# A change to a kernel

A Trainium2 kernel in Tile for eight cores. Each change is traced through the code before it is run; then its result is given, and at the end why.

## The inputs

From the reference program:

~~~python
kernel_name = 'mk_xattn_ffn_d1_seqx_r4_cc21e9'
~~~

The reference program's inputs, by name, type and shape, before any split over the cores:

~~~text
x: bfloat16 [32, 128, 1024]
ctx_4096: bfloat16 [32, 128, 1024]
L0_xattn_Wq: bfloat16 [128, 128]
L0_xattn_bq: bfloat16 [128]
L0_xattn_Wk: bfloat16 [128, 128]
L0_xattn_bk: bfloat16 [128]
L0_xattn_Wv: bfloat16 [128, 128]
L0_xattn_bv: bfloat16 [128]
L0_xattn_Wo: bfloat16 [128, 128]
L0_xattn_bo: bfloat16 [128]
L0_ffn_gate_w: bfloat16 [8, 1024]
L0_ffn_lora_A: bfloat16 [8, 64, 1024]
L0_ffn_lora_B: bfloat16 [8, 1024, 64]
~~~

## The kernel

This version passes the check below.

~~~python
import numpy as np
import ml_dtypes
import concourse.bass as bass
import concourse.tile as tile
from concourse import mybir
from concourse.kernels.custom_comms.operand import DstId, remote_transfer
from concourse.libnrt import (
    PhysicalAddress,
    get_dma_mask_from_physical,
    logical_to_physical_core_id,
)
BF = mybir.dt.bfloat16
F32 = mybir.dt.float32
ALU = mybir.AluOpType
ACTF = mybir.ActivationFunctionType
AX = mybir.AxisListType
NB = 4
T = 1024
EPS = 1e-5
def input_shard_spec():
    return {
        "x": (("core_a", "core_b", "hbm"), None, None),
        "ctx_4096": (("core_a", "core_b", "hbm"), None, None),
        "L0_ffn_lora_A": (None, None, ("core_a", "core_b", "hbm")),
        "L0_ffn_lora_B": (None, ("core_a", "core_b", "hbm"), None),
        "L0_ffn_gate_w": (None, ("core_a", "core_b", "hbm")),
    }
def _consts():
    p = np.arange(128)
    ident = np.eye(128, dtype=np.float32)
    i = (p % 32)[:, None]
    k = np.arange(16)[None, :]
    late = np.where((k <= i - 1) & (k >= i - 16), 0.0, -1e30)
    early = np.where(i < 16, np.where(k >= i, 0.0, -1e30), np.where(k <= i - 17, 0.0, -1e30))
    heads = (p[:, None] // 16 == p[None, :] // 16).astype(np.float32)
    padm = np.zeros((128, 2, 128), np.float32)
    padm[0, 0] = np.where((p % 8 == 0) & (p // 8 < 8), -1.0, 0.0)
    padm[0, 1] = np.where((p % 8 == 0) & (p // 8 >= 8), -1.0, 0.0)
    return np.concatenate([ident, early, late, heads, padm.reshape(128, 256)], axis=1).astype(ml_dtypes.bfloat16)
def _arm_route(arm):
    rank = arm.logical % 8
    first = logical_to_physical_core_id(arm.logical - rank, arm.node_id_4, trn_type="TRN2")
    to = PhysicalAddress.from_phys(first, node_id=arm.node_id_4)
    mask = get_dma_mask_from_physical(arm.pa.phys, first) if rank else 0
    return rank, to, mask
def kernel(tc, ins, outs):
    nc = tc.nc
    x, ctx, out = ins["x"], ins["ctx_4096"], outs[0]
    cdram = nc.inline_tensor(_consts(), name="kconsts")
    ALLC = [list(range(8))]
    ET = mybir.EngineType
    PE, SP, POOL, ACT, DVE = ET.PE, ET.SP, ET.Pool, ET.Activation, ET.DVE
    with (
        tc.sbuf_pool(name="const", bufs=1) as cp,
        tc.sbuf_pool(name="work", bufs=2) as wk,
        tc.sbuf_pool(name="small", bufs=3) as sm,
        tc.psum_pool(name="psS", bufs=2) as psS,
        tc.psum_pool(name="psT", bufs=2) as psT,
        tc.psum_pool(name="psA", bufs=1) as psA,
        tc.psum_pool(name="psB", bufs=1) as psB,
        tc.psum_pool(name="psP", bufs=1) as psP,
        tc.psum_pool(name="psF", bufs=1) as psF,
    ):
        nc.scalar.preload_act_table_set("natural_log_exp_and_others")
        def bank(pool):
            names = {id(psA): "pa", id(psB): "pb", id(psP): "pp", id(psF): "pf", id(psT): "pt", id(psS): "S"}
            return pool.tile([128, 512], F32, name=names[id(pool)])
        def bank_bf(pool):
            return bank(pool)[:].bitcast(BF).rearrange("p (i d) -> p i d", d=128)
        cst = cp.tile([128, 128 + 32 + 128 + 256], BF, name="cst")
        ident = cst[:, 0:128]
        mask = cst[:, 128:160].rearrange("p (s k) -> p s k", s=2)
        heads = cst[:, 160:288]
        padm = cst[:, 288:544].rearrange("p (n t) -> p n t", n=2)
        w_nat = cp.tile([128, 4, 128], BF, name="w_nat")
        wT = cp.tile([128, 4, 128], BF, name="wT")
        xs = [cp.tile([128, T], BF, name=f"x{b}") for b in range(NB)]
        cs = [cp.tile([128, 1152], BF, name=f"c{b}") for b in range(NB)]
        bcol = cp.tile([128, 4], BF, name="bcol")
        bvb = cp.tile([128, 128], BF, name="bvb")
        a_nat = cp.tile([128, 4, 128], BF, name="a_nat")
        b_nat = cp.tile([128, 8, 64], BF, name="b_nat")
        g_nat = cp.tile([8, 128], BF, name="g_nat")
        kbd = [cp.tile([128, 8, 1040], BF, name=f"kbd{i}") for i in range(2)]
        vbd = [cp.tile([128, 8, 3, 8, 48], BF, name=f"vbd{i}") for i in range(2)]
        qlo = [cp.tile([128, 32, 32], BF, name=f"qlo{i}") for i in range(2)]
        qhi = [cp.tile([128, 32, 32], BF, name=f"qhi{i}") for i in range(2)]
        fmine = cp.tile([128, 1032], BF, name="fmine")
        fw = cp.tile([128, 8, 1032], BF, name="fw")
        zcol = cp.tile([128, 1], F32, name="zcol")
        epsc = cp.tile([128, 1], F32, name="epsc")
        bq4 = cp.tile([128, 1], F32, name="bq4")
        bkf = cp.tile([128, 1], F32, name="bkf")
        bof = cp.tile([128, 1], F32, name="bof")
        def load_w(n, w):
            nc.sync.dma_start(out=w_nat[:, n, :], in_=ins["L0_xattn_" + w][:, :])
        def load_b(n, w):
            nc.sync.dma_start(out=bcol[:, n:n + 1], in_=ins["L0_xattn_" + w][:].rearrange("(p o) -> p o", o=1))
        def load_c(b):
            nc.sync.dma_start(out=cs[b][:, 8:1032], in_=ctx[b])
        def load_x(b):
            nc.sync.dma_start(out=xs[b][:], in_=x[b])
        def load_ffn():
            nc.sync.dma_start(out=a_nat[:], in_=ins["L0_ffn_lora_A"][:, :, :].flatten_outer_dims().rearrange("(p c) d -> p c d", c=4))
            nc.sync.dma_start(out=b_nat[:], in_=ins["L0_ffn_lora_B"][:, :, :].rearrange("e p r -> p e r"))
            nc.sync.dma_start(out=g_nat[:], in_=ins["L0_ffn_gate_w"][:, :])
        def kflat(i, h):
            return kbd[i][:, h, :].bitcast(F32)
        def vflat(i, k):
            return vbd[i][:, k].rearrange("p b c d -> p (b c d)").bitcast(F32)
        def pads(b):
            nc.vector.memset(cs[b][:, 0:8], 0.0)
            nc.vector.memset(cs[b][:, 1032:1152], 0.0)
        def transpose_w(n, pool, eng):
            p = bank_bf(pool)
            nc.tensor.transpose(p[:, 0, :], w_nat[:, n, :], ident)
            (nc.scalar.copy if eng == "act" else nc.vector.tensor_copy)(wT[:, n, :], p[:, 0, :])
        def ln_stats(st, src, hf):
            nc.vector.bn_stats(st[:, hf, :], src[:, 512 * hf:512 * (hf + 1)])
        def ln_moments(st):
            mv = sm.tile([128, 2], F32, name="mv")
            nc.vector.bn_aggr(mv[:], st[:])
            return mv
        def ln_scale(mv):
            lv = sm.tile([128, 1], F32, name="lv")
            nc.scalar.activation(lv[:], mv[:, 1:2], ACTF.Ln, bias=epsc[:, 0:1])
            rstd = sm.tile([128, 1], F32, name="rstd")
            nc.scalar.activation(rstd[:], lv[:], ACTF.Exp, scale=-0.5)
            return mv, rstd
        def ln_apply(dst, src, scale):
            mv, rstd = scale
            nc.vector.tensor_scalar(dst, src, mv[:, 0:1], rstd[:, 0:1], op0=ALU.subtract, op1=ALU.mult)
        class Batch:
            def __init__(self, b):
                self.b = b
                self.kb, self.vb, self.ql, self.qh = kbd[b % 2], vbd[b % 2], qlo[b % 2], qhi[b % 2]
                self.xt, self.ct = xs[b], cs[b]
            def ln1a(self):
                st = sm.tile([128, 2, 6], F32, name="stats")
                for hf in range(2):
                    ln_stats(st, self.xt, hf)
                self.mv1 = ln_moments(st)
            def ln1s(self):
                self.sc1 = ln_scale(self.mv1)
            def ln1b(self):
                self.xn = wk.tile([128, T], BF, name="xn")
                ln_apply(self.xn[:], self.xt[:], self.sc1)
            def perm(self):
                self.cperm = wk.tile([128, 9, 16, 8], BF, name="cperm")
                nc.gpsimd.tensor_copy(self.cperm[:], self.ct[:].rearrange("c (g b k) -> c g k b", b=8, k=16))
            def K(self, hf, pool=None):
                if hf == 0:
                    self.ks = wk.tile([128, T], BF, name="ks")
                pk = bank(pool or psP)
                nc.tensor.matmul(pk[:], wT[:, 0, :], self.ct[:, 8 + 512 * hf:8 + 512 * (hf + 1)], start=True, stop=True)
                nc.scalar.activation(self.ks[:, 512 * hf:512 * (hf + 1)], pk[:], ACTF.Identity, bias=bkf[:, 0:1])
            def kdma(self, *engs):
                for h in range(8):
                    engs[h % len(engs)].dma_start(out=self.kb[16 * h:16 * h + 16, h, 8:1032], in_=self.ks[16 * h:16 * h + 16, :])
            def V(self, gt, pool=None):
                if gt == 0:
                    self.vt = wk.tile([128, 3, 8, 16, 3], BF, name="vt")
                pv = bank(pool or psP)
                for g in range(3):
                    G = 3 * gt + g
                    edge = G in (0, 8)
                    nc.tensor.matmul(
                        pv[:, 128 * g:128 * (g + 1)],
                        self.cperm[:, G].rearrange("c k b -> c (k b)"),
                        wT[:, 1, :], start=True, stop=not edge)
                    if edge:
                        nc.tensor.matmul(pv[:, 128 * g:128 * (g + 1)], padm[:, G // 8, :], bvb[:],
                                         start=False, stop=True)
                nc.scalar.copy(
                    self.vt[:, gt, :, :, :].rearrange("p h d g -> p g (h d)"),
                    pv[:, 0:384].rearrange("p (g n) -> p g n", g=3))
            def vdma(self, eng):
                for h in range(8):
                    eng.dma_start(
                        out=self.vb[16 * h:16 * h + 16, :, :, h, :],
                        in_=self.vt[:, :, h, :, :].rearrange("p t d g -> p t (d g)"))
            def Q(self, hf, pool=None):
                if hf == 0:
                    self.qs = wk.tile([128, 32, 32], BF, name="qs")
                pq = bank(pool or psP)
                nc.tensor.matmul(pq[:], wT[:, 2, :], self.xn[:, 512 * hf:512 * (hf + 1)], start=True, stop=True)
                nc.scalar.activation(self.qs[:, 16 * hf:16 * (hf + 1), :].rearrange("p a b -> p (a b)"), pq[:],
                                     ACTF.Identity, bias=bq4[:, 0:1], scale=0.25)
            def qhalves(self, hf, eng):
                w = slice(16 * hf, 16 * (hf + 1))
                eng.tensor_copy(self.ql[:, w, 0:16], self.qs[:, w, 0:16])
                eng.tensor_copy(self.qh[:, w, 16:32], self.qs[:, w, 16:32])
            def S(self, qt):
                if qt == 0:
                    self.at = wk.tile([128, 2, T], BF, name="at")
                    self.E = {}
                    self.SS = {}
                S = self.SS[qt] = bank(psS)[:].rearrange("p (s g n) -> p s g n", s=2, g=2)
                nc.tensor.matmul(
                    S.rearrange("p s g n -> p s (g n)").rearrange("p s (m k) -> p s m k", k=16), ident,
                    mask.unsqueeze(2).broadcast_to([128, 2, 16, 16]),
                    start=True, stop=False, skip_group_check=True)
                for g in range(2):
                    for i in range(3):
                        for jj in range(4):
                            j = 8 * qt + 4 * g + jj
                            s, q_, blk = ((0, self.ql, 2 * j), (0, self.qh, 2 * j + 2), (1, self.qs, 2 * j + 1))[i]
                            nc.tensor.matmul(
                                S[32 * jj:32 * jj + 32, s, g, :].rearrange("p (h k) -> p h k", k=16),
                                q_[:, j, :], self.kb[:, :, 16 * blk:16 * blk + 16],
                                start=False, stop=False, skip_group_check=True,
                                tile_position=(0, 32 * jj))
                self.nm = sm.tile([128, 16], BF, name="nm")
                nc.vector.tensor_reduce(
                    self.nm[:], S.rearrange("p s g (h k) -> p (g h) s k", k=16), axis=AX.XY, op=ALU.max, negate=True)
            def N(self, qt):
                S = self.SS[qt]
                nc.tensor.matmul(
                    S.rearrange("p s g (h k) -> p s (g h) k", k=16), ident,
                    self.nm[:].unsqueeze(1).unsqueeze(3).broadcast_to([128, 2, 16, 16]),
                    start=False, stop=True, skip_group_check=True)
                E = self.E[qt] = wk.tile([128, 2, 2, 128], BF, name="E")
                nc.scalar.activation(E[:], S, ACTF.Exp)
            def X(self, qt):
                pt = bank_bf(psT)
                for s in range(2):
                    for g in range(2):
                        nc.tensor.transpose(pt[:, 2 * s + g, :], self.E[qt][:, s, g, :], ident)
                nc.vector.tensor_copy(
                    self.at[:, :, 256 * qt:256 * (qt + 1)].rearrange("p s (g q) -> p s g q", g=2),
                    pt[:, 0:4, :].rearrange("p (s g) q -> p s g q", s=2))
            def Z(self, hf):
                self.pz = pz = bank(psB)
                for s in range(2):
                    nc.tensor.matmul(pz[:], heads, self.at[:, s, 512 * hf:512 * (hf + 1)], start=(s == 0), stop=(s == 1))
            def A(self, hf):
                pz = self.pz
                lz = wk.tile([128, 512], F32, name="lz")
                nc.scalar.activation(lz[:], pz[:], ACTF.Ln)
                rz = wk.tile([128, 512], BF, name="rz")
                nc.scalar.activation(rz[:], lz[:], ACTF.Exp, scale=-1.0)
                pa = bank(psA)
                def av(blk, s, q0, q1, start=False, stop=False):
                    G, bb = blk // 8, blk % 8
                    nc.tensor.matmul(
                        pa[:, q0 - 512 * hf:q1 - 512 * hf],
                        self.vb[:, bb, G // 3, :, :].rearrange("p h (d g) -> p (h d) g", g=3)[:, :, G % 3],
                        self.at[:, s, q0:q1], start=start, stop=stop, skip_group_check=True)
                for jj in range(16):
                    j = 16 * hf + jj
                    av(2 * j + 1, 1, 32 * j, 32 * j + 32, start=(jj == 0))
                for jj in range(17):
                    j = 16 * hf + jj
                    lo, hi = max(32 * j - 16, 512 * hf), min(32 * j + 16, 512 * (hf + 1))
                    av(2 * j, 0, lo, hi, stop=(jj == 16))
                self.ao = wk.tile([128, 512], BF, name="ao")
                nc.vector.tensor_tensor(self.ao[:], pa[:], rz[:], op=ALU.mult)
            def O(self, hf):
                if hf == 0:
                    self.x2 = wk.tile([128, T], BF, name="x2")
                    self.st2 = sm.tile([128, 2, 6], F32, name="stats")
                po = bank(psB)
                nc.tensor.matmul(po[:], wT[:, 3, :], self.ao[:], start=True, stop=True)
                c = slice(512 * hf, 512 * (hf + 1))
                nc.vector.scalar_tensor_tensor(self.x2[:, c], po[:], bof[:, 0:1], self.xt[:, c], op0=ALU.add, op1=ALU.add)
                ln_stats(self.st2, self.x2, hf)
                if hf == 1:
                    self.mv2 = ln_moments(self.st2)
            def O1(self):
                self.sc2 = ln_scale(self.mv2)
            def O2(self):
                self.x2n = wk.tile([128, T], BF, name="x2n")
                ln_apply(self.x2n[:], self.x2[:], self.sc2)
            def FT(self):
                self.x2nT = wk.tile([128, 8, 128], BF, name="x2nT")
                pt = bank_bf(psT)
                for i in range(8):
                    nc.tensor.transpose(pt[:, i, :], self.x2n[:, 128 * i:128 * (i + 1)], ident)
                nc.scalar.copy(self.x2nT[:], pt)
            def FG(self):
                pl = bank(psF)
                for i in range(8):
                    nc.tensor.matmul(pl[:, 0:8], self.x2nT[:, i, :], fw[:, i, 1024:1032], start=(i == 0), stop=(i == 7))
                lg = sm.tile([128, 8], F32, name="lg")
                nc.vector.tensor_copy(lg[:], pl[:, 0:8])
                top = sm.tile([128, 8], F32, name="top")
                nc.vector.max(top[:], lg[:])
                nt = sm.tile([128, 1], F32, name="nt")
                nc.vector.tensor_scalar(nt[:], top[:, 0:1], -1.0, None, op0=ALU.mult)
                ex = sm.tile([128, 8], F32, name="ex")
                nc.scalar.activation(ex[:], lg[:], ACTF.Exp, bias=nt[:, 0:1])
                self.route = lg, top, ex
            def FG2(self):
                lg, top, ex = self.route
                sel = sm.tile([128, 8], F32, name="sel")
                ssum = sm.tile([128, 1], F32, name="ssum")
                nc.vector.scalar_tensor_tensor(sel[:], lg[:], top[:, 1:2], ex[:], op0=ALU.is_ge, op1=ALU.mult, accum_out=ssum[:])
                rs = sm.tile([128, 1], F32, name="rs")
                nc.vector.reciprocal(rs[:], ssum[:])
                self.wx = wk.tile([128, 8, 16], BF, name="wx")
                nc.scalar.mul(self.wx[:], sel[:].unsqueeze(2).broadcast_to([128, 8, 16]), rs[:, 0:1])
            def FH(self, part):
                if part == 0:
                    self.ph = bank(psF)
                for c in (0, 1) if part == 0 else (2, 3):
                    for i in range(8):
                        nc.tensor.matmul(self.ph[:, 128 * c:128 * (c + 1)], fw[:, i, 128 * c:128 * (c + 1)],
                                         self.x2nT[:, i, :], start=(i == 0), stop=(i == 7))
            def FW(self):
                pw = bank(psT)
                nc.tensor.matmul(pw[:, 0:128], self.wx[:].rearrange("p e r -> p (e r)"), ident, start=True, stop=True)
                self.wf = wf = wk.tile([128, 128], BF, name="wf")
                nc.scalar.copy(wf[:], pw[:, 0:128])
            def FW2(self):
                wf = self.wf
                self.hw = wk.tile([128, 4, 128], BF, name="hw")
                nc.vector.tensor_tensor(self.hw[:], self.ph[:].rearrange("p (c t) -> p c t", c=4),
                                        wf[:].unsqueeze(1).broadcast_to([128, 4, 128]), op=ALU.mult)
            def FY(self, hf, pool=None):
                py = bank(pool or psF)
                for c in range(4):
                    nc.tensor.matmul(py[:], self.hw[:, c, :], fw[:, 4 * hf:4 * hf + 4, 512 + 128 * c:640 + 128 * c],
                                     start=(c == 0), stop=(c == 3))
                c = slice(512 * hf, 512 * (hf + 1))
                nc.vector.tensor_tensor(self.xt[:, c], py[:], self.x2[:, c], op=ALU.add)
        def ffn_weights():
            pt = bank_bf(psT)
            bflat = b_nat[:].rearrange("p e r -> p (e r)").rearrange("p (q c) -> p q c", c=4)
            for c in range(4):
                nc.tensor.transpose(pt[:, c, :], a_nat[:, c, :], ident)
            for c in range(4):
                nc.tensor.transpose(pt[:, 4 + c, :], bflat[:, :, c], ident)
            nc.vector.tensor_copy(fmine[:, 0:1024], pt.rearrange("p i d -> p (i d)"))
            pt2 = bank_bf(psF)
            nc.tensor.transpose(pt2[:, 0, 0:8], g_nat[:], cst[0:8, 0:8])
            nc.vector.tensor_copy(fmine[:, 1024:1032], pt2[:, 0, 0:8])
            cc.remote_dma_broadcast_einops(fw[:], fmine[:], remote_sem=cc.sems[0], repeat="R p f -> S p R f")
            cc.wait_inc(cc.sems[0], 16, acquire=[fw[:]])
        out4 = out[:, :, :].rearrange("(r n) p f -> n r p f", n=NB)
        widths = [T] * (NB - 1) + [T // 2] * 2
        bufs = [nc.dram_tensor(f"recv{i}", [7, 128, w], BF) for i, w in enumerate(widths)]
        cols = [(b, 0, T) for b in range(NB - 1)] + [(NB - 1, 0, T // 2), (NB - 1, T // 2, T)]
        def deliver(send=(), store=()):
            for arm in tc.SwitchCoreId([POOL, SP], n=256):
                rank, to, mask = _arm_route(arm)
                if rank:
                    for i in send:
                        b, lo, hi = cols[i]
                        cc.remote_dma_fused([remote_transfer(
                            dst_ids=[DstId(rid=to.rid, pnc=to.pnc)], dma_engine_mask=mask,
                            remote_sem=cc.sems[1 + i].sem, src=xs[b][:, lo:hi], dst=bufs[i][rank - 1])])
                else:
                    for i in store:
                        b, lo, hi = cols[i]
                        nc.sync.dma_start(out=out4[b, 0][:, lo:hi], in_=xs[b][:, lo:hi])
                        cc.wait_inc(cc.sems[1 + i], 3 * 16 + 4 * 8, acquire=[bufs[i][:, :, :]])
                        nc.sync.dma_start(out=out4[b, 1:8][:, :, lo:hi], in_=bufs[i][:, :, :])
        with (
            tc.collective(replica_groups=ALLC, shared_outs=[fw[:]] + [t[:, :, :] for t in bufs],
                          sems=1 + len(bufs)) as cc,
            tc.manual_schedule(engines={PE, SP, POOL, ACT, DVE}),
        ):
            B = [Batch(b) for b in range(NB)]
            load_c(0)
            load_w(0, "Wk")
            nc.sync.dma_start(out=cst[:], in_=cdram[:, :])
            load_b(0, "bk")
            load_x(0)
            load_w(1, "Wv")
            load_w(2, "Wq")
            load_b(2, "bq")
            nc.sync.dma_start(out=bvb[:], in_=ins["L0_xattn_bv"][:].rearrange("(o f) -> o f", o=1).broadcast_to([128, 128]))
            load_c(1)
            load_w(3, "Wo")
            load_b(1, "bv")
            load_b(3, "bo")
            load_x(1)
            nc.vector.memset(zcol[:], 0.0)
            nc.vector.memset(epsc[:], EPS)
            pads(0)
            for h in range(8):
                if h % 2 == 0:
                    nc.vector.memset(kflat(0, h), 0.0)
                else:
                    nc.scalar.copy(kflat(0, h), zcol[:].broadcast_to([128, 520]))
            for h in range(7):
                nc.gpsimd.memset(vflat(0, h), 0.0)
            nc.scalar.copy(vflat(0, 7), zcol[:].broadcast_to([128, 576]))
            def zero_q(i, eng):
                eng.memset(qlo[i][:].bitcast(F32)[:, :, 8:16], 0.0)
                eng.memset(qhi[i][:].bitcast(F32)[:, :, 0:8], 0.0)
            zero_q(0, nc.vector)
            B[0].perm()
            def warm(n, pool):
                p = bank(pool)
                for _ in range(n):
                    nc.tensor.matmul(p[:], kbd[0][:, 0, 0:128], kbd[0][:, 0, 0:512], start=True, stop=True)
            warm(7, psS)
            transpose_w(0, psA, "act")
            nc.vector.tensor_copy(bkf[:], bcol[:, 0:1])
            B[0].K(0, psP)
            B[0].K(1, psB)
            B[0].kdma(nc.sync, nc.gpsimd)
            B[0].ln1a()
            transpose_w(1, psT, "dve")
            transpose_w(2, psF, "dve")
            nc.vector.tensor_scalar(bq4[:], bcol[:, 2:3], 0.25, None, op0=ALU.mult)
            B[0].ln1s()
            B[0].ln1b()
            B[0].V(0, psA)
            B[0].V(1, psP)
            B[0].V(2, psB)
            B[0].vdma(nc.gpsimd)
            B[0].Q(0, psT)
            B[0].Q(1, psF)
            for b in range(1, NB):
                pads(b)
            for h in range(2):
                nc.vector.memset(kflat(1, h), 0.0)
            for hf in range(2):
                B[0].qhalves(hf, nc.vector)
            for h in range(2, 6):
                nc.scalar.copy(kflat(1, h), zcol[:].broadcast_to([128, 520]))
            B[1].ln1a()
            load_ffn()
            for b in range(2, NB):
                load_c(b)
                load_x(b)
            warm(6, psS)
            def wo_setup():
                transpose_w(3, psF, "dve")
                pb = bank(psB)
                nc.tensor.matmul(pb[:, 0:1], wT[:, 3, :], bcol[:, 1:2], start=True, stop=True)
                nc.vector.tensor_tensor(bof[:], pb[:, 0:1], bcol[:, 3:4], op=ALU.add)
            prev = None
            def slot(b, q, x0, x1, x2):
                nonlocal prev
                for f in x0:
                    f()
                B[b].S(q)
                if prev:
                    B[prev[0]].X(prev[1])
                for f in x1:
                    f()
                B[b].N(q)
                prev = (b, q)
                for f in x2:
                    f()
            def second_kbd():
                for h in range(6, 8):
                    nc.vector.memset(kflat(1, h), 0.0)
            def second_vbd():
                for h in range(8):
                    nc.gpsimd.memset(vflat(1, h), 0.0)
            L = lambda f, *a: (lambda: f(*a))
            for b in range(NB):
                me = B[b]
                nx = B[b + 1] if b + 1 < NB else None
                n2 = B[b + 2] if b + 2 < NB else None
                p1 = B[b - 1] if b >= 1 else None
                p2 = B[b - 2] if b >= 2 else None
                x = [[[], [], []] for _ in range(4)]
                def put(q, i, *fs):
                    x[q][i] += fs
                if p2:
                    put(0, 0, p2.FW2)
                if nx:
                    put(0, 1, nx.perm)
                if b == 0:
                    put(0, 1, second_kbd, L(zero_q, 1, nc.gpsimd), second_vbd, L(nx.K, 0), nx.ln1s, nx.ln1b)
                if p2:
                    put(0, 1, L(p2.FY, 0))
                if nx:
                    put(0, 1 if b else 2, L(nx.K, 1), L(nx.kdma, nc.sync))
                if p1:
                    put(0, 1, L(p1.Z, 1))
                    put(0, 2, L(p1.A, 1))
                if nx:
                    put(1, 1, L(nx.V, 0))
                if b == 0:
                    put(1, 1, wo_setup)
                if p2:
                    put(1, 1, L(p2.FY, 1))
                if p1:
                    put(1, 1, L(p1.O, 1))
                    put(1, 2, p1.O1, p1.O2)
                if nx:
                    put(1, 2, L(nx.Q, 0), L(nx.qhalves, 0, nc.gpsimd))
                if nx:
                    put(2, 1, L(nx.V, 1))
                if p1:
                    put(2, 1, p1.FT)
                if b == 0:
                    put(2, 1, ffn_weights)
                if p2:
                    put(2, 1, L(deliver, [b - 2], []))
                if n2:
                    put(2, 1, n2.ln1a)
                put(2, 1, L(me.Z, 0))
                put(2, 2, L(me.A, 0))
                if nx:
                    put(2, 2, L(nx.Q, 1), L(nx.qhalves, 1, nc.gpsimd))
                if p1:
                    put(2, 2, p1.FG)
                if n2:
                    put(2, 2, n2.ln1s)
                if nx:
                    put(3, 1, L(nx.V, 2), L(nx.vdma, nc.sync))
                if p1:
                    put(3, 1, p1.FG2, L(p1.FH, 0))
                put(3, 1, L(me.O, 0))
                if n2:
                    put(3, 1, n2.ln1b)
                if p2:
                    put(3, 1, L(deliver, [], [b - 2]))
                if p1:
                    put(3, 2, L(p1.FH, 1), p1.FW)
                if n2:
                    put(3, 2, L(n2.K, 0))
                for q in range(4):
                    slot(b, q, *x[q])
            a, z = B[NB - 2], B[NB - 1]
            z.X(3)
            a.FW2()
            z.Z(1)
            z.A(1)
            a.FY(0)
            z.O(1)
            a.FY(1, psP)
            z.O1()
            deliver([NB - 2], [])
            deliver([], [NB - 2])
            warm(6, psS)
            z.O2()
            z.FT()
            z.FG()
            z.FH(0)
            z.FG2()
            z.FH(1)
            z.FW()
            z.FW2()
            z.FY(0, psP)
            z.FY(1, psB)
            deliver([NB - 1, NB], [NB - 1, NB])
~~~

## The check

Each version is built for the chip and then run in the instruction-level simulator with its race detector on. The run must end, and the outputs must be finite and agree with the reference within bounds. A version can fail by a data race, a semaphore race, a deadlock, NaN or inf, wrong values, a read of memory that it has not written, or a refusal by the build. The simulator fills memory that was never written with NaN and refuses most reads of bytes that still belong to an earlier tile. Tile gives a tile its slot at its first write; tiles of one tag take their slots in the order in which the code first writes them, while other ready work may be reordered; a deadlock over slots is found when the kernel is built.

## Change 1, to the kernel above

~~~diff
--- before.py
+++ after.py
@@ -148,12 +148,15 @@
             def perm(self):
                 self.cperm = wk.tile([128, 9, 16, 8], BF, name="cperm")
                 nc.gpsimd.tensor_copy(self.cperm[:], self.ct[:].rearrange("c (g b k) -> c g k b", b=8, k=16))
-            def K(self, hf, pool=None):
+            def K(self, hf, pool=None, eng="act"):
                 if hf == 0:
                     self.ks = wk.tile([128, T], BF, name="ks")
                 pk = bank(pool or psP)
                 nc.tensor.matmul(pk[:], wT[:, 0, :], self.ct[:, 8 + 512 * hf:8 + 512 * (hf + 1)], start=True, stop=True)
-                nc.scalar.activation(self.ks[:, 512 * hf:512 * (hf + 1)], pk[:], ACTF.Identity, bias=bkf[:, 0:1])
+                if eng == "act":
+                    nc.scalar.activation(self.ks[:, 512 * hf:512 * (hf + 1)], pk[:], ACTF.Identity, bias=bkf[:, 0:1])
+                else:
+                    nc.vector.tensor_scalar(self.ks[:, 512 * hf:512 * (hf + 1)], pk[:], bkf[:, 0:1], None, op0=ALU.add)
             def kdma(self, *engs):
                 for h in range(8):
                     engs[h % len(engs)].dma_start(out=self.kb[16 * h:16 * h + 16, h, 8:1032], in_=self.ks[16 * h:16 * h + 16, :])
@@ -174,9 +177,9 @@
                 nc.scalar.copy(
                     self.vt[:, gt, :, :, :].rearrange("p h d g -> p g (h d)"),
                     pv[:, 0:384].rearrange("p (g n) -> p g n", g=3))
-            def vdma(self, eng):
+            def vdma(self, *engs):
                 for h in range(8):
-                    eng.dma_start(
+                    engs[h % len(engs)].dma_start(
                         out=self.vb[16 * h:16 * h + 16, :, :, h, :],
                         in_=self.vt[:, :, h, :, :].rearrange("p t d g -> p t (d g)"))
             def Q(self, hf, pool=None):
@@ -229,43 +232,43 @@
                 nc.vector.tensor_copy(
                     self.at[:, :, 256 * qt:256 * (qt + 1)].rearrange("p s (g q) -> p s g q", g=2),
                     pt[:, 0:4, :].rearrange("p (s g) q -> p s g q", s=2))
-            def Z(self, hf):
+            def Z(self, lo, hi):
                 self.pz = pz = bank(psB)
                 for s in range(2):
-                    nc.tensor.matmul(pz[:], heads, self.at[:, s, 512 * hf:512 * (hf + 1)], start=(s == 0), stop=(s == 1))
-            def A(self, hf):
-                pz = self.pz
+                    nc.tensor.matmul(pz[:, 0:hi - lo], heads, self.at[:, s, lo:hi], start=(s == 0), stop=(s == 1))
+            def A(self, lo, hi):
+                n = hi - lo
                 lz = wk.tile([128, 512], F32, name="lz")
-                nc.scalar.activation(lz[:], pz[:], ACTF.Ln)
+                nc.scalar.activation(lz[:, 0:n], self.pz[:, 0:n], ACTF.Ln)
                 rz = wk.tile([128, 512], BF, name="rz")
-                nc.scalar.activation(rz[:], lz[:], ACTF.Exp, scale=-1.0)
+                nc.scalar.activation(rz[:, 0:n], lz[:, 0:n], ACTF.Exp, scale=-1.0)
                 pa = bank(psA)
                 def av(blk, s, q0, q1, start=False, stop=False):
                     G, bb = blk // 8, blk % 8
                     nc.tensor.matmul(
-                        pa[:, q0 - 512 * hf:q1 - 512 * hf],
+                        pa[:, q0 - lo:q1 - lo],
                         self.vb[:, bb, G // 3, :, :].rearrange("p h (d g) -> p (h d) g", g=3)[:, :, G % 3],
                         self.at[:, s, q0:q1], start=start, stop=stop, skip_group_check=True)
-                for jj in range(16):
-                    j = 16 * hf + jj
-                    av(2 * j + 1, 1, 32 * j, 32 * j + 32, start=(jj == 0))
-                for jj in range(17):
-                    j = 16 * hf + jj
-                    lo, hi = max(32 * j - 16, 512 * hf), min(32 * j + 16, 512 * (hf + 1))
-                    av(2 * j, 0, lo, hi, stop=(jj == 16))
+                for j in range(lo // 32, hi // 32):
+                    av(2 * j + 1, 1, 32 * j, 32 * j + 32, start=(j == lo // 32))
+                for j in range(lo // 32, hi // 32 + 1):
+                    av(2 * j, 0, max(32 * j - 16, lo), min(32 * j + 16, hi), stop=(j == hi // 32))
                 self.ao = wk.tile([128, 512], BF, name="ao")
-                nc.vector.tensor_tensor(self.ao[:], pa[:], rz[:], op=ALU.mult)
-            def O(self, hf):
-                if hf == 0:
+                nc.vector.tensor_tensor(self.ao[:, 0:n], pa[:, 0:n], rz[:, 0:n], op=ALU.mult)
+            def O(self, lo, hi):
+                if lo == 0:
                     self.x2 = wk.tile([128, T], BF, name="x2")
-                    self.st2 = sm.tile([128, 2, 6], F32, name="stats")
+                    self.st2 = sm.tile([128, 3, 6], F32, name="stats2")
+                    self.nst = 0
                 po = bank(psB)
-                nc.tensor.matmul(po[:], wT[:, 3, :], self.ao[:], start=True, stop=True)
-                c = slice(512 * hf, 512 * (hf + 1))
-                nc.vector.scalar_tensor_tensor(self.x2[:, c], po[:], bof[:, 0:1], self.xt[:, c], op0=ALU.add, op1=ALU.add)
-                ln_stats(self.st2, self.x2, hf)
-                if hf == 1:
-                    self.mv2 = ln_moments(self.st2)
+                nc.tensor.matmul(po[:, 0:hi - lo], wT[:, 3, :], self.ao[:, 0:hi - lo], start=True, stop=True)
+                nc.vector.scalar_tensor_tensor(self.x2[:, lo:hi], po[:, 0:hi - lo], bof[:, 0:1], self.xt[:, lo:hi],
+                                               op0=ALU.add, op1=ALU.add)
+                nc.vector.bn_stats(self.st2[:, self.nst, :], self.x2[:, lo:hi])
+                self.nst += 1
+                if hi == T:
+                    self.mv2 = sm.tile([128, 2], F32, name="mv")
+                    nc.vector.bn_aggr(self.mv2[:], self.st2[:, 0:self.nst, :])
             def O1(self):
                 self.sc2 = ln_scale(self.mv2)
             def O2(self):
@@ -278,27 +281,25 @@
                     nc.tensor.transpose(pt[:, i, :], self.x2n[:, 128 * i:128 * (i + 1)], ident)
                 nc.scalar.copy(self.x2nT[:], pt)
             def FG(self):
-                pl = bank(psF)
+                self.pl = pl = bank(psT)
                 for i in range(8):
                     nc.tensor.matmul(pl[:, 0:8], self.x2nT[:, i, :], fw[:, i, 1024:1032], start=(i == 0), stop=(i == 7))
-                lg = sm.tile([128, 8], F32, name="lg")
-                nc.vector.tensor_copy(lg[:], pl[:, 0:8])
-                top = sm.tile([128, 8], F32, name="top")
-                nc.vector.max(top[:], lg[:])
                 nt = sm.tile([128, 1], F32, name="nt")
-                nc.vector.tensor_scalar(nt[:], top[:, 0:1], -1.0, None, op0=ALU.mult)
-                ex = sm.tile([128, 8], F32, name="ex")
-                nc.scalar.activation(ex[:], lg[:], ACTF.Exp, bias=nt[:, 0:1])
-                self.route = lg, top, ex
+                nc.vector.tensor_reduce(nt[:], pl[:, 0:8], axis=AX.X, op=ALU.max, negate=True)
+                self.top = sm.tile([128, 8], F32, name="top")
+                nc.vector.max(self.top[:], pl[:, 0:8])
+                self.ex = sm.tile([128, 8], F32, name="ex")
+                nc.scalar.activation(self.ex[:], pl[:, 0:8], ACTF.Exp, bias=nt[:, 0:1])
             def FG2(self):
-                lg, top, ex = self.route
                 sel = sm.tile([128, 8], F32, name="sel")
                 ssum = sm.tile([128, 1], F32, name="ssum")
-                nc.vector.scalar_tensor_tensor(sel[:], lg[:], top[:, 1:2], ex[:], op0=ALU.is_ge, op1=ALU.mult, accum_out=ssum[:])
+                nc.vector.scalar_tensor_tensor(sel[:], self.pl[:, 0:8], self.top[:, 1:2], self.ex[:],
+                                               op0=ALU.is_ge, op1=ALU.mult, accum_out=ssum[:])
                 rs = sm.tile([128, 1], F32, name="rs")
                 nc.vector.reciprocal(rs[:], ssum[:])
                 self.wx = wk.tile([128, 8, 16], BF, name="wx")
-                nc.scalar.mul(self.wx[:], sel[:].unsqueeze(2).broadcast_to([128, 8, 16]), rs[:, 0:1])
+                nc.vector.tensor_scalar(self.wx[:], sel[:].unsqueeze(2).broadcast_to([128, 8, 16]), rs[:, 0:1], None,
+                                        op0=ALU.mult)
             def FH(self, part):
                 if part == 0:
                     self.ph = bank(psF)
@@ -337,9 +338,10 @@
             cc.remote_dma_broadcast_einops(fw[:], fmine[:], remote_sem=cc.sems[0], repeat="R p f -> S p R f")
             cc.wait_inc(cc.sems[0], 16, acquire=[fw[:]])
         out4 = out[:, :, :].rearrange("(r n) p f -> n r p f", n=NB)
-        widths = [T] * (NB - 1) + [T // 2] * 2
+        widths = [T] * (NB - 1) + [T // 4] * 4
         bufs = [nc.dram_tensor(f"recv{i}", [7, 128, w], BF) for i, w in enumerate(widths)]
-        cols = [(b, 0, T) for b in range(NB - 1)] + [(NB - 1, 0, T // 2), (NB - 1, T // 2, T)]
+        cols = [(b, 0, T) for b in range(NB - 1)] + [(NB - 1, T // 4 * i, T // 4 * (i + 1)) for i in (0, 2, 1, 3)]
+        LAST = list(range(NB - 1, NB + 3))
         def deliver(send=(), store=()):
             for arm in tc.SwitchCoreId([POOL, SP], n=256):
                 rank, to, mask = _arm_route(arm)
@@ -350,9 +352,10 @@
                             dst_ids=[DstId(rid=to.rid, pnc=to.pnc)], dma_engine_mask=mask,
                             remote_sem=cc.sems[1 + i].sem, src=xs[b][:, lo:hi], dst=bufs[i][rank - 1])])
                 else:
+                    for b in sorted({cols[i][0] for i in store}):
+                        nc.sync.dma_start(out=out4[b, 0], in_=xs[b][:])
                     for i in store:
                         b, lo, hi = cols[i]
-                        nc.sync.dma_start(out=out4[b, 0][:, lo:hi], in_=xs[b][:, lo:hi])
                         cc.wait_inc(cc.sems[1 + i], 3 * 16 + 4 * 8, acquire=[bufs[i][:, :, :]])
                         nc.sync.dma_start(out=out4[b, 1:8][:, :, lo:hi], in_=bufs[i][:, :, :])
         with (
@@ -361,9 +364,9 @@
             tc.manual_schedule(engines={PE, SP, POOL, ACT, DVE}),
         ):
             B = [Batch(b) for b in range(NB)]
-            load_c(0)
             load_w(0, "Wk")
             nc.sync.dma_start(out=cst[:], in_=cdram[:, :])
+            load_c(0)
             load_b(0, "bk")
             load_x(0)
             load_w(1, "Wv")
@@ -378,6 +381,7 @@
             nc.vector.memset(zcol[:], 0.0)
             nc.vector.memset(epsc[:], EPS)
             pads(0)
+            pads(1)
             for h in range(8):
                 if h % 2 == 0:
                     nc.vector.memset(kflat(0, h), 0.0)
@@ -399,7 +403,7 @@
             transpose_w(0, psA, "act")
             nc.vector.tensor_copy(bkf[:], bcol[:, 0:1])
             B[0].K(0, psP)
-            B[0].K(1, psB)
+            B[0].K(1, psB, "dve")
             B[0].kdma(nc.sync, nc.gpsimd)
             B[0].ln1a()
             transpose_w(1, psT, "dve")
@@ -410,10 +414,11 @@
             B[0].V(0, psA)
             B[0].V(1, psP)
             B[0].V(2, psB)
-            B[0].vdma(nc.gpsimd)
+            B[0].vdma(nc.gpsimd, nc.sync)
+            B[1].perm()
             B[0].Q(0, psT)
             B[0].Q(1, psF)
-            for b in range(1, NB):
+            for b in range(2, NB):
                 pads(b)
             for h in range(2):
                 nc.vector.memset(kflat(1, h), 0.0)
@@ -453,6 +458,7 @@
                 for h in range(8):
                     nc.gpsimd.memset(vflat(1, h), 0.0)
             L = lambda f, *a: (lambda: f(*a))
+            H = T // 2
             for b in range(NB):
                 me = B[b]
                 nx = B[b + 1] if b + 1 < NB else None
@@ -464,7 +470,7 @@
                     x[q][i] += fs
                 if p2:
                     put(0, 0, p2.FW2)
-                if nx:
+                if nx and b:
                     put(0, 1, nx.perm)
                 if b == 0:
                     put(0, 1, second_kbd, L(zero_q, 1, nc.gpsimd), second_vbd, L(nx.K, 0), nx.ln1s, nx.ln1b)
@@ -473,8 +479,8 @@
                 if nx:
                     put(0, 1 if b else 2, L(nx.K, 1), L(nx.kdma, nc.sync))
                 if p1:
-                    put(0, 1, L(p1.Z, 1))
-                    put(0, 2, L(p1.A, 1))
+                    put(0, 1, L(p1.Z, H, T))
+                    put(0, 2, L(p1.A, H, T))
                 if nx:
                     put(1, 1, L(nx.V, 0))
                 if b == 0:
@@ -482,22 +488,25 @@
                 if p2:
                     put(1, 1, L(p2.FY, 1))
                 if p1:
-                    put(1, 1, L(p1.O, 1))
-                    put(1, 2, p1.O1, p1.O2)
+                    put(1, 1, L(p1.O, H, T))
                 if nx:
                     put(1, 2, L(nx.Q, 0), L(nx.qhalves, 0, nc.gpsimd))
+                if p1:
+                    put(1, 2, p1.O1)
+                if p1:
+                    put(2, 1, p1.O2)
                 if nx:
                     put(2, 1, L(nx.V, 1))
-                if p1:
-                    put(2, 1, p1.FT)
                 if b == 0:
                     put(2, 1, ffn_weights)
                 if p2:
                     put(2, 1, L(deliver, [b - 2], []))
+                put(2, 1, L(me.Z, 0, H))
                 if n2:
                     put(2, 1, n2.ln1a)
-                put(2, 1, L(me.Z, 0))
-                put(2, 2, L(me.A, 0))
+                if p1:
+                    put(2, 2, p1.FT)
+                put(2, 2, L(me.A, 0, H))
                 if nx:
                     put(2, 2, L(nx.Q, 1), L(nx.qhalves, 1, nc.gpsimd))
                 if p1:
@@ -508,37 +517,63 @@
                     put(3, 1, L(nx.V, 2), L(nx.vdma, nc.sync))
                 if p1:
                     put(3, 1, p1.FG2, L(p1.FH, 0))
-                put(3, 1, L(me.O, 0))
+                if p1 and not nx:
+                    put(3, 1, L(p1.FH, 1), p1.FW)
+                put(3, 1, L(me.O, 0, H))
                 if n2:
                     put(3, 1, n2.ln1b)
                 if p2:
                     put(3, 1, L(deliver, [], [b - 2]))
-                if p1:
-                    put(3, 2, L(p1.FH, 1), p1.FW)
-                if n2:
-                    put(3, 2, L(n2.K, 0))
+                if nx:
+                    if p1:
+                        put(3, 2, L(p1.FH, 1), p1.FW)
+                    if n2:
+                        put(3, 2, L(n2.K, 0))
+                else:
+                    put(3, 2, p1.FW2, L(me.Z, H, H + H // 2), L(p1.FY, 0), L(me.A, H, H + H // 2), L(p1.FY, 1, psP),
+                        L(deliver, [b - 1], []), L(me.O, H, H + H // 2))
                 for q in range(4):
                     slot(b, q, *x[q])
-            a, z = B[NB - 2], B[NB - 1]
+            z = B[NB - 1]
             z.X(3)
-            a.FW2()
-            z.Z(1)
-            z.A(1)
-            a.FY(0)
-            z.O(1)
-            a.FY(1, psP)
+            z.Z(H + H // 2, T)
+            z.A(H + H // 2, T)
+            z.O(H + H // 2, T)
             z.O1()
-            deliver([NB - 2], [])
             deliver([], [NB - 2])
-            warm(6, psS)
-            z.O2()
-            z.FT()
+            warm(7, psS)
+            x2n = wk.tile([128, T], BF, name="x2n")
+            z.x2nT = wk.tile([128, 8, 128], BF, name="x2nT")
+            for hf in range(2):
+                ln_apply(x2n[:, H * hf:H * (hf + 1)], z.x2[:, H * hf:H * (hf + 1)], z.sc2)
+            for hf in range(2):
+                pt = bank_bf(psT)
+                for i in range(4):
+                    c = H * hf + 128 * i
+                    nc.tensor.transpose(pt[:, i, :], x2n[:, c:c + 128], ident)
+                (nc.scalar.copy if hf == 0 else nc.vector.tensor_copy)(z.x2nT[:, 4 * hf:4 * hf + 4, :], pt[:, 0:4, :])
+            ph = bank(psF)
+            def experts(i0, i1):
+                for c in range(4):
+                    for i in range(i0, i1):
+                        nc.tensor.matmul(ph[:, 128 * c:128 * (c + 1)], fw[:, i, 128 * c:128 * (c + 1)], z.x2nT[:, i, :],
+                                         start=(c == 0 and i == 0), stop=(i == 7), skip_group_check=True)
+            py = [bank(psP), bank(psB)]
+            nc.tensor.matmul(py[1][:], ident, z.x2[:, H:T], start=True, stop=False)
+            experts(0, 4)
             z.FG()
-            z.FH(0)
+            experts(4, 8)
             z.FG2()
-            z.FH(1)
             z.FW()
-            z.FW2()
-            z.FY(0, psP)
-            z.FY(1, psB)
-            deliver([NB - 1, NB], [NB - 1, NB])
+            hw = wk.tile([128, 4, 128], BF, name="hw")
+            for c in range(4):
+                nc.vector.tensor_tensor(hw[:, c, :], ph[:, 128 * c:128 * (c + 1)], z.wf[:], op=ALU.mult)
+            for c in range(4):
+                for hf in range(2):
+                    nc.tensor.matmul(py[hf][:], hw[:, c, :], fw[:, 4 * hf:4 * hf + 4, 512 + 128 * c:640 + 128 * c],
+                                     start=(c == 0 and hf == 0), stop=(c == 3))
+            for k in range(2):
+                c = slice(256 * k, 256 * (k + 1))
+                nc.vector.tensor_tensor(z.xt[:, c], py[0][:, c], z.x2[:, c], op=ALU.add)
+                nc.scalar.copy(z.xt[:, H + 256 * k:H + 256 * (k + 1)], py[1][:, c])
+            deliver(LAST, LAST)
~~~

### Trace

1. The diff in order.
   - `K` gains `eng`; a VectorE `tensor_scalar` reads `pk` (PSUM) and `bkf`, and writes `ks`.
   - `vdma` alternates engines over h.
   - `Z`, `A`, `O` take column ranges; `stats2` is a new `sm` tag [128,3,6]; `bn_aggr` reads `0:nst`.
   - `FG` moves from psF to psT and keeps `pl` in PSUM until `FG2`; `wx` moves to VectorE.
   - The last batch is split into four quarters; there are 7 receive buffers and 8 semaphores; rank 0 stores `xs[b]` once.
   - Load order changes; `pads(1)` and `B[1].perm` come earlier.
   - Slot lists move O2, FT and Z; for b=3, batch 2's FFN end and z's third quarter go into slot 3.
   - The tail is rewritten with x2n halves, `experts`, `py` pair and four quarters delivered.

2. `K` on VectorE: one PSUM tensor input, a [128,1] fp32 scalar, bf16 output to SBUF. `nc.vector.tensor_copy(bkf[:], ...)` precedes it on the same engine. The two halves of `ks` are disjoint, and `kdma` depends on both. Legal and ordered.

3. `vdma(nc.gpsimd, nc.sync)`: could SP wait on V while V needs a load queued behind it on SP? V reads `cperm`, wT[1], `padm`, `bvb`. All those loads, and c1 and x1, are issued before the first `kdma`. The later `load_ffn` and `load_c(2)` are not needed by batch 0. No cycle.

4. `B[1].perm` reads all 1152 columns of cs[1]. Columns 0:8 and 1032:1152 come from `pads(1)`, now before it; 8:1032 from `load_c(1)`. `pads(2)` and `pads(3)` still run through `range(2, NB)`. With `if nx and b`, batch 1 is not permuted twice. Tag cperm has two slots: batches 0 and 1 fill them; batch 2 takes batch 0's after its V. Covered.

5. `A` over ranges. For (0,512): odd blocks j=0..15, even j=0..16, with [0,16) first and [496,512) last. For (512,768): odd j=16..23; even j=16..24, first [512,528), middle j=20 [624,656), last [752,768). For (768,1024): j=24..31, then j=24..32; block 64 gives G=8, bb=0, within vbd. The first matmul alone has start; the Trainium skill's PSUM page says it clears the bank's bits, so other columns overwrite first and then accumulate. Each column gets one odd and one even block, as in the old halves.

6. Are at[512:768] written when z.Z(512,768) runs in slot (3,3)'s x2? `slot` calls S(3), then X(2), which writes `256*2:256*3`; Z follows. The last quarter follows `z.X(3)`. Yes.

7. psB order at b=3: `me.O(0,H)` po; then Z's pz, read by A's Ln; then O's po; then the tail's Z, A, O; then py[1]. Each previous reader is issued before the next writer. At ordinary b, `me.Z` in (2,1) has its A in (2,2), and between them only psP and psT are used. `self.pz` is replaced only after A has used it.

8. psT, two slots. In (2,2): FT's pt, then FG's pl. Slot 3: X(2)'s pt takes FT's slot after the scalar copy; FW's pw comes after FG2 in (3,1), which precedes FW in every branch. Tail: pt half 0, pt half 1, pl after the scalar copy of half 0, pw after the vector copy of half 1. Those copies are before FG in VectorE and ScalarE order. Does another psT user fall between FG and FG2? `V` and `Q` in the loop use psP by default. No cycle.

9. psF: with FG gone, FH's `ph` runs until FW2. For b=3: FH(0), FH(1), FW in (3,1); FW2 and then FY(0) on psF in (3,2); the tail's `ph` comes after FY(0)'s add. FY(1, psP) precedes py[0] on psP. Clean.

10. FG operands: `tensor_reduce`, `max` and Exp read pl; VectorE and ScalarE reading one bank is a collision by the PSUM page, but both reach the same tile, and the scheduler layer orders same-bank pairs of two engines; Exp also needs `nt`, and `max` sits between. FG2's fused op has one PSUM tensor; `ex` and `top` are SBUF. The `is_ge` compare uses the same fp32 values on both sides. Math unchanged.

11. `bn_stats` over 512, 256, 256 for z, aggregated over three records. Does `bn_aggr` weight by count? Each record has six values, and only the builder's convention tells whether counts are among them. The Trainium skill does not say. For batches 0..2 nst=2 with equal counts, as before. `O` resets nst at lo==0. This stays the main numeric uncertainty; no printed line shows a fault.

12. Tail accumulation. `experts(0,4)`: start only at c=0,i=0. c=1's i=0 finds cleared bits and overwrites; `experts(4,8)` adds i=4..7; stop at i=7. FG in between writes another bank. py[1]: the identity matmul with start puts x2[:,512:1024] in; hf=1 never starts again. py[0]: start at c=0. Final: k=0 writes xt 0:256 on VectorE as py0+x2, and 512:768 on ScalarE from py1 with x2 inside; k=1 writes 256:512 and 768:1024. All four quarters exactly once; the two engines read different banks.

13. x2n and x2nT: `ln_apply` halves write all of x2n before the transposes; eight blocks of x2nT are filled before FG. Tags keep their shapes, two slots each; a's x2nT is last read by FH(1) earlier. x2 has two live tiles at most, since batch b-2's FY ends in slot 1 before O(0) in slot 3.

14. Delivery. `cols[3:7]` start at 0, 512, 256, 768, width 256, matching the bufs' widths. `LAST` is 3..6; semaphores 1..7 exist with `sems=1+7`. Each has seven senders with the same masks, so the count 3*16+4*8 still fits. The rank-0 store of xs[3] occurs only in the final call, when all columns are written. `deliver([2])` in slot (3,3) follows both FYs of batch 2; its store is in the tail. Do the four sends share a semaphore? No, each has its own.

15. mv and rstd tags, three slots: p1's mv2 (slot 1) is read by O2 in (2,1), before n2.ln1a's mv is written. No overflow.

16. No fault follows from the lines. The riskiest new access is `pl` held in psT across X(2); FG2 before FW closes it. The remaining doubt is `bn_aggr` with unequal chunks. The forecast is a pass.

Verdict before the run: it passes the check (chance of passing: 80 in 100).

### Result

The version passed the check.

## Why change 1 passed

A near version read memory that it had not written, or went out of bounds:

~~~text
concourse.bass_interp.WorkerFailure: Worker process crashed during simulation: 1 (exit code 1), 2 (exit code 1), 3 (exit code 1), 4 (exit code 1), 5 (exit code 1), 6 (exit code 1), 7 (exit code 1), 8 (exit code 1)
Worker 1 raised RuntimeError: Attempt to read data for sbuf tensor c1_130 (id: 14) accessed memory that's partially uninitialized
(The other workers' errors are in this exception's `raised`, and on stderr.)
~~~

From that version to this one:

~~~diff
--- before.py
+++ after.py
@@ -382,4 +382,5 @@
             nc.vector.memset(epsc[:], EPS)
             pads(0)
+            pads(1)
             for h in range(8):
                 if h % 2 == 0:
@@ -418,5 +419,5 @@
             B[0].Q(0, psT)
             B[0].Q(1, psF)
-            for b in range(1, NB):
+            for b in range(2, NB):
                 pads(b)
             for h in range(2):
~~~

The easiest place to break is `B[1].perm()`, moved up to follow `B[0].vdma(nc.gpsimd, nc.sync)`. It copies all 1152 columns of `cs[1]` through `self.ct[:].rearrange(...)`, but `load_c(1)` writes only 8:1032. Columns 0:8 and 1032:1152 come from `pads(1)` alone. The added `pads(1)`, directly after `pads(0)`, stands ahead of `B[1].perm()` in the code, so the copy depends on those memsets. The loop `for b in range(2, NB)` then covers batches 2 and 3, which are permuted only inside the slot loop, after it.

The near version lacks the early `pads(1)` and pads batch 1 in `for b in range(1, NB)`, which stands after `B[1].perm()`. There the memsets are later writers and cannot feed the earlier read. All eight workers crashed; worker 1's message names `c1_130` as "partially uninitialized". That fits a tile whose middle is loaded and whose 128 edge columns are not. The message names the tensor but not the reading instruction; `perm` is the only code that reads those edge columns (`K` reads 8:1032 alone), and its call for batch 1 comes before the pads. The rule is in the check as stated and in the message: a version can fail by a read of memory that it has not written, and here such a read is refused.

How a chip would treat the near version is not run.

The trace in hindsight. The forecast was right. Step 4 decided it: it splits `cs[1]` into 0:8, 8:1032 and 1032:1152 and names `pads(1)` as the earlier writer. Step 16 ranked `pl` in psT as the riskiest access instead; the near run shows that the `perm` read was the one a sibling version lost.

Step 7 is false in "between them only psP and psT are used". Between `me.Z` in (2,1) and `me.A` in (2,2) come `B[b].N(q)`, which writes the psS bank, and, for b of 1 or more, FT on psT. `nx.V` on psP stands before `me.Z`. psB stays untouched, so the step's conclusion holds.

Step 3 goes too far in saying that `load_ffn` is not needed by batch 0: batch 0's `FG` and `FH` read `fw`, which `ffn_weights` fills from those loads. What holds is that batch 0's `V` does not need them, and that is enough for the step's conclusion.

Step 11's doubt about `bn_aggr` over 512, 256 and 256 columns is settled as far as the check's bounds go, in the simulator.

To carry over. When a full-tile read such as `perm` is moved earlier, list the writer of every column range, edge pads included, and check that each stands before the read in code order.
